# A change to a kernel

A Trainium2 kernel in raw Bass. Each change is traced through the code before it is run; then its result is given, and at the end why.

## The inputs

From the reference program:

~~~python
kernel_name = 'mk_adj_preln_d4_adj_r2_fb45a6'
~~~

The reference program's inputs, by name, type and shape:

~~~text
x: float32 [8, 1024, 128]
adj: int32 [8, 1024, 1024]
L0_gnn_W: float32 [256, 128]
L0_gnn_b: float32 [128]
L1_gnn_W_msg: float32 [128, 128]
L1_gnn_W_upd: float32 [128, 128]
L1_gnn_bias: float32 [128]
L2_gnn_W: float32 [128, 128]
L2_gnn_a: float32 [1, 256]
L3_gnn_W: float32 [128, 128]
L3_gnn_a: float32 [1, 256]
~~~

## The kernel

This version passes the check below. Parts that the changes do not touch are left out, as marked.

~~~python
from contextlib import ExitStack
import numpy as np
import concourse.bass as bass
from concourse import mybir
DT = mybir.dt
ALU = mybir.AluOpType
ACT = mybir.ActivationFunctionType
AX = mybir.AxisListType
B, N, C = 8, 1024, 128
# ... lines 10 to 22 stand in the diff
    x_v = x.rearrange("b (t p) c -> b p t c", p=P)
    out_v = out.rearrange("b (t p) c -> b p t c", p=P)
    adj_v = adj.rearrange("b (t p) m -> b p t m", p=P)
    table = [nc.dram_tensor(f"h0_table{i}", [ROWS, C], f32, kind="Internal").ap() for i in range(2)]
    ctx = ExitStack()
    with ctx:
        def sb(name, shape, dt=f32):
            return ctx.enter_context(nc.sbuf_tensor(name, shape, dt))
        def ps(name, shape, dt=f32):
            return ctx.enter_context(nc.psum_tensor(name, shape, dt))
# ... lines 33 to 46 stand in the diff
        zrow = sb("zrow", [1, C])
        w0_s = sb("w0_s", [P, 2, C])
        w1m_s, w1u_s, w2_s, w3_s = (sb(n, [P, C]) for n in ("w1m_s", "w1u_s", "w2_s", "w3_s"))
        w2t, w3t = sb("w2t", [P, C]), sb("w3t", [P, C])
# ... lines 51 to 83 stand in the diff
        split3 = sb("split3", [P, T, 3], bf16)
# ... lines 85 to 93 stand in the diff
        rsum = sb("rsum", [P, T])
        mean_s = sb("mean_s", [P, C])
        ps_d = ps("ps_d", [P, N])
        ps_z = ps("ps_z", [P, 2, HALF])
        ps_t = [ps(f"ps_t{i}", [P, N], f16) for i in range(2)]
        ps_zb = ps_z[0:6, 1, :].bitcast(bf16)
        s_w = sem("s_w")
        s_iota = sem("s_iota")
# ... lines 102 to 104 left out
        s_wsd = sem("s_wsd")
        s_wsc = sem("s_wsc")
# ... lines 107 to 113 stand in the diff
        s_idx = sem("s_idx")
        s_rows = [sem(f"s_rows{i}") for i in range(2)]
        s_pool = sem("s_pool")
# ... lines 117 to 126 left out
        s_hi, s_rest, s_mid, s_lo = sem("s_hi"), sem("s_rest"), sem("s_mid"), sem("s_lo")
# ... lines 128 to 134 stand in the diff
        s_sp = sem("s_sp")
# ... lines 136 to 139 left out
        s_peak = sem("s_peak")
        s_z = sem("s_z")
# ... lines 142 to 150 left out
        s_chain = sem("s_chain")
        block = ctx.enter_context(nc.Block())
        def over_graphs(eng, lead0, body, last):
            lead0()
            body(0, 0, None)
            with eng.Fori(0, (B - 2) // 2) as k:
                body(2 * k + 1, 1, 2 * k)
                body(2 * k + 2, 0, 2 * k + 1)
            body(B - 1, 1, B - 2)
            last()
        @block.sync
        def _(sp):
            for dst, src in ((w0_s[:, :, :], w0.rearrange("(k p) c -> p k c", p=P)), (w1m_s[:, :], w1m),
                             (w1u_s[:, :], w1u), (w2_s[:, :], w2), (w3_s[:, :], w3)):
                sp.dma_start(dst, src).then_inc(s_w, 16)
            for dst, src in ((a2_s, a2), (a3_s, a3)):
                sp.dma_start(dst[:, :], src.rearrange("a (k c) -> (a c) k", k=2), allow_slow_non_contiguous=True).then_inc(s_w, 16)
# ... lines 168 to 184 stand in the diff
            def lead0():
# ... lines 186 to 243 stand in the diff
            A_.activation(w2t[:, :], ps_d[:, 0:P], ACT.Copy).then_inc(s_wc, 1)
            A_.activation(w3t[:, :], ps_d[:, P:2 * P], ACT.Copy).then_inc(s_wc, 1)
# ... lines 246 to 261 stand in the diff
                act.wait_ge(s_pv, 2 * d + layer - 1)
                A_.activation(vmat[:, :, 0:C], ps_d[:, :].rearrange("p (t c) -> p t c", t=T), ACT.Copy)\
                  .then_inc(s_vm, 1)
            def exps(d, layer, half, m):
                one = layer == 2
# ... lines 267 to 270 left out
                slot = u % 2
                k1, k2 = (-1.0, -SLOPE) if one else (1.0, 1.0)
                act.wait_ge(s_z, zbase + (u + 1 if one else 2 * u + 1))
                A_.activation(e_s[half][:, m, :], ps_z[:, slot if one else 0, :], ACT.Exp, scale=k1,
                              bias=bias1[:, m:m + 1]).then_inc(s_e, 1)
                if not one:
# ... lines 277 to 283 stand in the diff
                    q = half * (T // 2) + n
# ... lines 285 to 327 stand in the diff
            def mark(ins):
                ins.then_inc(s_chain, 1)
                done[0] += 1
            def step(ins):
                mark(ins)
                dve.wait_ge(s_chain, done[0])
            def clear():
# ... lines 335 to 348 stand in the diff
            mark(V.tensor_scalar(mask_neg[:, :], ident[:, :], -MASK_GAIN, None, ALU.mult))
# ... lines 350 to 355 stand in the diff
            def norm(src, dst):
                for t in range(T):
                    mark(V.bn_stats(st[:, t, :], src[:, t, :]))
                dve.wait_ge(s_chain, done[0])
                for t in range(T):
                    mark(V.bn_aggr(mv[:, t, :], st[:, t, :]))
                dve.wait_ge(s_chain, done[0])
                step(V.tensor_scalar(var[:, :], mv[:, :, 1], EPS, None, ALU.add))
                step(V.tensor_scalar(y0[:, :].bitcast(i32), var[:, :].bitcast(i32), -0.5, 1597463007.0, ALU.mult, ALU.add))
                for _ in range(3):
                    step(V.scalar_tensor_tensor(t0[:, :], y0[:, :], -0.5, y0[:, :], ALU.mult, ALU.mult))
                    step(V.tensor_tensor(t0[:, :], t0[:, :], var[:, :], ALU.mult))
                    step(V.scalar_tensor_tensor(y0[:, :], t0[:, :], 1.5, y0[:, :], ALU.add, ALU.mult))
                for t in range(T - 1):
                    mark(V.tensor_scalar(dst[:, t, :], src[:, t, :], mv[:, t, 0:1], y0[:, t:t + 1],
                                         ALU.subtract, ALU.mult))
                t = T - 1
                return V.tensor_scalar(dst[:, t, :], src[:, t, :], mv[:, t, 0:1], y0[:, t:t + 1],
# ... lines 374 to 393 stand in the diff
                dve.wait_ge(s_pt, d + 1)
                V.tensor_copy(pool_t[:, :], ps_z[:, :, :]).then_inc(s_poolt, 1)
# ... lines 396 to 399 left out
                mark(V.scalar_tensor_tensor(x_s[:, :, :], upd[:, :, :], 0.0, x_s[:, :, :], ALU.max, ALU.add))
                dve.wait_ge(s_chain, done[0])
# ... lines 402 to 408 stand in the diff
                dve.wait_ge(s_mid, d + 1)
                V.tensor_tensor(lo[:, :, :], rest[:, :, :], mid[:, :, :], ALU.subtract).then_inc(s_lo, 1)
                dve.wait_ge(s_up, d + 1)
# ... lines 412 to 418 stand in the diff
                for t in range(T):
                    mark(V.scalar_tensor_tensor(upd[:, t, :], ps_z[:, t // 4, (t % 4) * C:(t % 4 + 1) * C],
                                                rdeg[:, t:t + 1], upd[:, t, :], ALU.mult, ALU.add))
                dve.wait_ge(s_chain, done[0])
                step(V.scalar_tensor_tensor(x_s[:, :, :], upd[:, :, :], 0.0, x_s[:, :, :], ALU.max, ALU.add))
            def parts(col, dst, at):
                step(V.tensor_copy(dst[:, :, at], col))
                step(V.tensor_tensor(left[:, :], col, dst[:, :, at], ALU.subtract))
                step(V.tensor_copy(dst[:, :, at + 1], left[:, :]))
                return V.tensor_tensor(dst[:, :, at + 2], left[:, :], dst[:, :, at + 1], ALU.subtract)
# ... lines 429 to 440 stand in the diff
                    step(V.tensor_scalar(left[:, :], att[:, :, C], 0.0, None, ALU.is_equal))
                    step(V.tensor_tensor(rsum[:, :], att[:, :, C], left[:, :], ALU.add))
# ... lines 443 to 452 left out
            def layer2_end(d):
                attended(d, 2)
                V.tensor_scalar(upd[:, :, :], att[:, :, 0:C], 0.0, None, ALU.min).then_inc(s_neg, 1)
# ... lines 456 to 472 stand in the diff
                step(V.tensor_scalar(zmax[:, :], wmax[:, :], -1.0, least[:, 0:1], ALU.add, ALU.add))
                step(V.tensor_tensor(zmax[:, :], zmax[:, :], sd[:, :, 0], ALU.add))
                step(V.scalar_tensor_tensor(peak[:, :], zmax[:, :], SLOPE, zmax[:, :], ALU.mult, ALU.max))
                mark(V.tensor_tensor(ucol[:, :], sd[:, :, 0], peak[:, :], ALU.subtract))
                V.scalar_tensor_tensor(vcol[:, :], sd[:, :, 0], SLOPE, peak[:, :], ALU.mult, ALU.subtract).then_inc(s_peak, 1)
                dve.wait_ge(s_peak, d + 1)
                dve.wait_ge(s_chain, done[0])
                step(parts(ucol[:, :], split6, 0))
                parts(vcol[:, :], split6, 3).then_inc(s_sp, 1)
            def layer3_end(d):
# ... lines 483 to 485 left out
                for t in range(T):
                    i = V.scalar_tensor_tensor(x_s[:, t, :], mean_s[:, :], empty[:, t:t + 1], x_s[:, t, :],
                                               ALU.mult, ALU.add)
                    if t < T - 1:
                        mark(i)
                    else:
# ... lines 492 to 555 stand in the diff
        def _(pe):
            mm = nc.tensor.matmul
            pe.wait_ge(s_w, 16 * 9)
            pe.wait_ge(s_const, 1)
            nc.tensor.transpose(ps_d[:, 0:P], w2_s[:, :], ident[:, :]).then_inc(s_wt, 1)
            nc.tensor.transpose(ps_d[:, P:2 * P], w3_s[:, :], ident[:, :]).then_inc(s_wt, 1)
            pe.wait_ge(s_wc, 2)
            mm(ps_d[:, 0:2], w2t[:, :], a2_s[:, :], start=True, stop=True).then_inc(s_wsd, 1)
            mm(ps_d[:, 2:4], w3_s[:, :], a3_s[:, :], start=True, stop=True).then_inc(s_wsd, 1)
            pe.wait_ge(s_wsc, 2)
            def transposes(src, dst):
                for t in range(T):
                    last = nc.tensor.transpose(dst(t), src[:, t, :], ident[:, :])
                return last
            def to_d(t):
# ... lines 571 to 580 stand in the diff
                for t in range(T):
# ... lines 582 to 595 stand in the diff
                pe.wait_ge(s_htc, 3 * d + layer)
            def project(dst, w):
# ... lines 598 to 612 stand in the diff
                h_transposes(d, layer)
                for t in range(T):
                    mm(ps_z[:, 0, 2 * t:2 * t + 2], h_t[:, t * P:(t + 1) * P], wsd, start=True, stop=True)
                project(to_d, w).then_inc(s_pv, 1)
            def part_rows(value, split, n):
                pe.wait_ge(s_sp, value)
                for t in range(T):
# ... lines 620 to 629 stand in the diff
                    pe.wait_ge(s_em, 32 * d + (layer - 2) * 16 + (half + 1) * T)
                o = 16 * d + (layer - 2) * 8 + q
                if q >= 2:
                    pe.wait_ge(s_oc, o - 1)
                for m in range(T):
# ... lines 635 to 669 stand in the diff
                    sums(d, 3, 1, n)
                pe.wait_ge(s_oc, 16 * d + 15)
# ... lines 672 to 687 stand in the diff
    import concourse.bacc as bacc
# ... lines 689 to 699 left out
~~~

## The check

Each version is built for the chip and then run in the instruction-level simulator with its race detector on. The run must end, and the outputs must be finite and agree with the reference within bounds. A version can fail by a data race, a semaphore race, a deadlock, NaN or inf, wrong values, a read of memory that it has not written, or a refusal by the build. The simulator fills memory that was never written with NaN and refuses most reads of bytes that still belong to an earlier tile.

## Change 1, to the kernel above

~~~diff
--- before.py
+++ after.py
@@ -10,13 +10,19 @@
 P = 128
 T = N // P
 S = 25
-ROUNDS = (S + 7) // 8
+SLOTS = S
+ROUNDS = (SLOTS + 7) // 8
+K8 = 8 * ROUNDS
+MEM = 4
+Q = N // MEM
+PAT = 2 ** MEM
+CODE = 128
 HALF = N // 2
 SLOPE = 0.2
 EPS = 1e-5
 FP8_BIG = 2.0 ** 15
 MASK_GAIN = 2.0 ** 85
-ROWS = N + 1
+ROWS = Q * PAT + 1
 def build(nc, x, adj, w0, b0, w1m, w1u, b1, w2, a2, w3, a3, out):
     f32, f16, bf16, i32, u32, fp8 = DT.float32, DT.float16, DT.bfloat16, DT.int32, DT.uint32, DT.float8e5
     V, A_, G = nc.vector, nc.scalar, nc.gpsimd
@@ -33,14 +39,20 @@
         def sem(name):
             return ctx.enter_context(nc.semaphore(name))
         part_i = sb("part_i", [P, P], i32)
-        col_i = sb("col_i", [P, N], i32)
+        group_i = sb("group_i", [P, Q], i32)
+        member_i = sb("member_i", [P, 32], i32)
         part = sb("part", [P, P])
         ident = sb("ident", [P, P])
         ident16 = sb("ident16", [P, P], f16)
         mask_pos = sb("mask_pos", [P, P], bf16)
         mask_neg = sb("mask_neg", [P, P], bf16)
         identb = sb("identb", [P, P], bf16)
-        desc = sb("desc", [P, N], f16)
+        group = sb("group", [P, Q], f16)
+        member = sb("member", [P, 32])
+        weigh = sb("weigh", [P, 32], f16)
+        weigh_f = sb("weigh_f", [P, 32])
+        first_row = sb("first_row", [P, P], f16)
+        keep = sb("keep", [P, T, K8])
         sel_a = sb("sel_a", [P, P], bf16)
         sel_b = sb("sel_b", [P, P], bf16)
         inv_n = sb("inv_n", [P, P])
@@ -51,33 +63,47 @@
         a2_s, a3_s = sb("a2_s", [P, 2]), sb("a3_s", [P, 2])
         w2sd, w3sd = sb("w2sd", [P, 2]), sb("w3sd", [P, 2])
         b0_s, b1_s = sb("b0_s", [P, C]), sb("b1_s", [P, C])
-        adj_s = [sb(f"adj_s{i}", [P, T, N], f16) for i in range(2)]
-        mask = sb("mask", [P, T, N], fp8)
+        adj_s = sb("adj_s", [P, T, N], f16)
+        adj_l = sb("adj_l", [P, 4, N], f16)
+        adj_t = [sb(f"adj_t{i}", [P, T, N], f16) for i in range(2)]
+        mask = [sb(f"mask{i}", [P, T, N], fp8) for i in range(2)]
         x_lead = sb("x_lead", [P, T, C])
         x_s = sb("x_s", [P, T, C])
-        h0 = [sb(f"h0_{i}", [P, T, C]) for i in range(2)]
-        vals = sb("vals", [P, N], f16)
-        top = sb("top", [P, 8 * ROUNDS], f16)
-        idx = [sb(f"idx{i}", [P, 8 * ROUNDS], u32) for i in range(2)]
-        rows = [sb(f"rows{i}", [P, S, C]) for i in range(2)]
+        h0 = sb("h0", [P, T, C])
+        subsets = [sb(f"subsets{g}", [P, PAT, C]) for g in range(2)]
+        code_s = [sb(f"code_s{i}", [P, Q]) for i in range(2)]
+        code = sb("code", [P, Q])
+        top = sb("top", [P, T, K8])
+        topi = sb("topi", [P, T, K8], i32)
+        cum = sb("cum", [P, T, K8])
+        idx = [sb(f"idx{i}", [P, T, K8], u32) for i in range(2)]
+        rows = [sb(f"rows{i}", [P, SLOTS, C]) for i in range(2)]
         pool = sb("pool", [P, T, C])
-        pool_t = sb("pool_t", [P, N])
         h = sb("h", [P, T, C])
         h_t = sb("h_t", [P, N])
-        upd = sb("upd", [P, T, C])
-        hi, mid, lo = (sb(n, [P, T, C], bf16) for n in ("hi", "mid", "lo"))
-        rest = sb("rest", [P, T, C])
         vmat = sb("vmat", [P, T, C + 1])
         att = sb("att", [P, T, C + 1])
         e_s = [sb(f"e_s{i}", [P, T, HALF]) for i in range(2)]
-        e_two = [sb(f"e_two{i}", [P, HALF]) for i in range(2)]
-        rel = sb("rel", [P, N])
+        e_two = sb("e_two", [P, 2, HALF])
+        rel = e_two[:, :, :].rearrange("p a n -> p (a n)")
+        def in_e(i, k, dt=f32):
+            flat = e_s[i][:, :, :].rearrange("p t n -> p (t n)").bitcast(dt)
+            return flat[:, k * N:(k + 1) * N].rearrange("p (t c) -> p t c", t=T)
+        h0_d = in_e(0, 0)
+        pool_t = in_e(0, 1).rearrange("p t c -> p (t c)")
+        upd = in_e(1, 0)
+        rest = in_e(1, 1)
+        hi, mid, lo = (in_e(1, k, bf16) for k in (4, 5, 6))
+        def in_h(k):
+            flat = h[:, :, :].rearrange("p t c -> p (t c)").bitcast(i32)
+            return flat[:, k * T * K8:(k + 1) * T * K8].rearrange("p (t k) -> p t k", t=T)
+        subset, count, over, less = (in_h(k) for k in range(4))
         st = sb("st", [P, T, 6])
         mv = sb("mv", [P, T, 2])
         y0 = sb("y0", [P, T])
         t0 = sb("t0", [P, T])
         var = sb("var", [P, T])
-        degsum = sb("degsum", [P, T])
+        degsum = [sb(f"degsum{i}", [P, T]) for i in range(2)]
         rdeg = sb("rdeg", [P, T])
         sd = sb("sd", [P, T, 2])
         bias1, bias2 = sb("bias1", [P, T]), sb("bias2", [P, T])
@@ -85,9 +111,7 @@
         split6 = sb("split6", [P, T, 6], bf16)
         left = sb("left", [P, T])
         left2 = sb("left2", [P, T])
-        row_s = sb("row_s", [P, N], bf16)
-        row_r = sb("row_r", [P, N], bf16)
-        row_uv = sb("row_uv", [P, N], bf16)
+        row = sb("row", [P, N], bf16)
         least = sb("least", [P, 1])
         wmax, zmax, peak, ucol, vcol, empty = (sb(n, [P, T]) for n in
                                                ("wmax", "zmax", "peak", "ucol", "vcol", "empty"))
@@ -107,7 +131,14 @@
         s_zero = sem("s_zero")
         s_xl = sem("s_xl")
         s_xs = sem("s_xs")
-        s_adj = [sem(f"s_adj{i}") for i in range(2)]
+        s_adj = sem("s_adj")
+        s_lead = [sem(f"s_lead{i}") for i in range(2)]
+        s_lt = sem("s_lt")
+        s_at = sem("s_at")
+        s_code = sem("s_code")
+        s_codes = sem("s_codes")
+        s_coded = sem("s_coded")
+        s_h0d = sem("s_h0d")
         s_gate = sem("s_gate")
         s_h0 = sem("s_h0")
         s_tab = sem("s_tab")
@@ -128,7 +159,6 @@
         s_upd = sem("s_upd")
         s_msg = sem("s_msg")
         s_x1 = sem("s_x1")
-        s_tr = sem("s_tr")
         s_mask = sem("s_mask")
         s_pv = sem("s_pv")
         s_vm = sem("s_vm")
@@ -168,17 +198,20 @@
             for dst, src in ((b0_s, b0), (b1_s, b1)):
                 sp.dma_start(dst[:, :], src.rearrange("(a c) -> a c", a=1).broadcast_to([P, C])).then_inc(s_w, 16)
             def lead(b):
-                sp.wait_ge(s_h0, b)
-                sp.dma_start(x_lead[:, :, :], x_v[b]).then_inc(s_xl, 16)
+                sp.wait_ge(s_h0, 2 * b)
+                sp.dma_start(x_lead[:, :, :], x[b].rearrange("(p t) c -> p t c", t=T)).then_inc(s_xl, 16)
             def put_table(b, par):
-                sp.wait_ge(s_h0, b + 1)
-                sp.sem_inc(s_gate, 1)
-                if not (isinstance(b, int) and b < 2):
-                    sp.wait_ge(s_pool, T * (b - 1))
-                sp.dma_start(table[par][0:N, :].rearrange("(t p) c -> p t c", p=P), h0[par][:, :, :]).then_inc(s_tab, 16)
-            def dense_in(d):
+                for g in range(2):
+                    sp.wait_ge(s_h0, 2 * b + g + 1)
+                    sp.dma_start(table[par][0:Q * PAT, :].rearrange("(p g r) c -> g p (r c)", g=2, r=PAT)[g],
+                                 subsets[g][:, :, :]).then_inc(s_tab, 16)
+            def dense_in(d, par):
                 sp.wait_ge(s_out, 16 * d + 16)
                 sp.dma_start(x_s[:, :, :], x_v[d]).then_inc(s_xs, 16)
+                sp.wait_ge(s_tab, 32 * d + 32)
+                single = table[par][0:Q * PAT, :].rearrange("(t a r) c -> r a t c", a=P // MEM, r=PAT)
+                for m in range(MEM):
+                    sp.dma_start(h0_d[m:P:MEM], single[PAT // 2 >> m]).then_inc(s_h0d, 16)
             def dense_out(d):
                 sp.wait_ge(s_y, d + 1)
                 sp.dma_start(out_v[d], x_s[:, :, :]).then_inc(s_out, 16)
@@ -186,58 +219,75 @@
                 sp.sem_inc(s_out, 16)
                 sp.wait_ge(s_const, 1)
                 for i in range(2):
-                    sp.dma_start(table[i][N:ROWS, :], zrow[:, :]).then_inc(s_zero, 16)
+                    sp.dma_start(table[i][Q * PAT:ROWS, :], zrow[:, :]).then_inc(s_zero, 16)
                 lead(0)
                 put_table(0, 0)
             def body(b, par, d):
                 if d is not None:
-                    dense_in(d)
+                    dense_in(d, 1 - par)
                 if not (isinstance(b, int) and b == B - 1):
                     lead(b + 1)
                     put_table(b + 1, 1 - par)
                 if d is not None:
                     dense_out(d)
             def last():
-                dense_in(B - 1)
+                dense_in(B - 1, 1)
                 dense_out(B - 1)
             over_graphs(sp, lead0, body, last)
             sp.wait_ge(s_out, 16 * B + 16)
         @block.gpsimd
         def _(gp):
             G.iota(part_i[:, :], [[0, P]], base=0, channel_multiplier=1).then_inc(s_iota, 1)
-            G.iota(col_i[:, :], [[-1, N]], base=N, channel_multiplier=0).then_inc(s_iota, 1)
+            G.iota(group_i[:, :], [[-CODE, Q]], base=CODE * Q, channel_multiplier=0).then_inc(s_iota, 1)
+            G.iota(member_i[:, :], [[-MEM, 32]], base=0, channel_multiplier=1).then_inc(s_iota, 1)
             G.memset(ident[:, :], 0.0).then_inc(s_iota, 1)
-            gp.wait_ge(s_iota, 3)
+            gp.wait_ge(s_iota, 4)
             G.affine_select(out=ident[:, :], in_=ident[:, :], compare_op=ALU.not_equal, fill=1.0, base=0,
                             pattern=[[-1, P]], channel_multiplier=1).then_inc(s_iota, 1)
             def gate():
                 gp.sem_inc(s_gate, 1)
-            def load_adj(b, par):
-                gp.dma_start(adj_s[par][:, :, :], adj_v[b]).then_inc(s_adj[par], 16)
-            def gather(b, b_par, t):
+            def load_pair(b, i):
+                gp.dma_start(adj_l[:, i % 2 * 2:i % 2 * 2 + 2, :], adj_v[b][:, 2 * i:2 * i + 2, :])\
+                  .then_inc(s_lead[i % 2], 16)
+            def gather(b, par, t):
                 slot = t % 2
-                gp.wait_ge(s_idx, T * b + t + 1)
                 if not (isinstance(b, int) and T * b + t < 2):
                     gp.wait_ge(s_pool, T * b + t - 1)
+                    gate()
+                for r in range(SLOTS):
+                    gp.indirect_dma_start(rows[slot][:, r, :], None, table[par],
+                                          bass.IndirectOffsetOnAxis(ap=idx[par][:, t, r:r + 1], axis=0))\
+                      .then_inc(s_rows[slot], 16)
+            def pairs(b, i):
+                if not (isinstance(b, int) and b == 0 and i < 2):
+                    gp.wait_ge(s_lt, T * b + 2 * i - 2)
+                    gate()
+                load_pair(b, i)
+            def body(b, par, d):
+                more = not (isinstance(b, int) and b == B - 1)
+                if d is not None:
+                    gp.wait_ge(s_peak, d)
+                    gate()
+                    gp.dma_start(adj_s[:, :, :], adj_v[d]).then_inc(s_adj, 16)
+                if more:
+                    pairs(b + 1, 0)
+                    pairs(b + 1, 1)
+                gp.wait_ge(s_tab, 32 * b + 32)
                 gate()
-                for r in range(S):
-                    gp.indirect_dma_start(rows[slot][:, r, :], None, table[b_par],
-                                          bass.IndirectOffsetOnAxis(ap=idx[slot][:, r:r + 1], axis=0))\
-                      .then_inc(s_rows[slot], 16)
-            def body(b, par, d):
-                gp.wait_ge(s_tab, 16 * b + 16)
+                gp.wait_ge(s_idx, b + 1)
                 gate()
                 for t in range(T):
                     gather(b, par, t)
-                    if t == T - 2 and not (isinstance(b, int) and b == B - 1):
-                        if d is not None:
-                            gp.wait_ge(s_peak, d + 1)
-                            gate()
-                        load_adj(b + 1, 1 - par)
+                    if more and t in (1, 2):
+                        pairs(b + 1, t + 1)
             def lead0():
-                load_adj(0, 0)
                 gp.wait_ge(s_zero, 32)
-            over_graphs(gp, lead0, body, lambda: None)
+                for i in range(4):
+                    pairs(0, i)
+            def last():
+                gp.wait_ge(s_peak, B - 1)
+                gp.dma_start(adj_s[:, :, :], adj_v[B - 1]).then_inc(s_adj, 16)
+            over_graphs(gp, lead0, body, last)
         @block.scalar
         def _(act):
             act.wait_ge(s_wt, 2)
@@ -246,16 +296,28 @@
             act.wait_ge(s_wsd, 2)
             A_.activation(w2sd[:, :], ps_d[:, 0:2], ACT.Copy).then_inc(s_wsc, 1)
             A_.activation(w3sd[:, :], ps_d[:, 2:4], ACT.Copy).then_inc(s_wsc, 1)
-            def masks(d):
+            def lead_tile(b, par, k):
+                if k < T:
+                    act.wait_ge(s_lt, T * b + k + 1)
+                    A_.activation(adj_t[par][:, :, k * P:(k + 1) * P],
+                                  ps_t[k % 2][:, :].rearrange("p (j n) -> p j n", j=T), ACT.Copy).then_inc(s_at, 1)
+                if k > 0:
+                    act.wait_ge(s_code, T * b + k)
+                    if k > 2:
+                        act.sem_inc(s_gate, 1)
+                        act.wait_ge(s_coded, T * b + k - 2)
+                    A_.activation(code_s[(k - 1) % 2][:, :], ps_t[(k - 1) % 2][:, :].bitcast(f32)[:, Q:2 * Q],
+                                  ACT.Copy).then_inc(s_codes, 1)
+            def masks(b, par):
+                act.wait_ge(s_at, T * b + T)
+                act.sem_inc(s_gate, 1)
                 for m in range(T):
-                    act.wait_ge(s_tr, T * d + m + 1)
-                    act.sem_inc(s_gate, 1)
-                    A_.activation(mask[:, m, :], ps_t[m % 2][:, :], ACT.Copy, scale=FP8_BIG, bias=-FP8_BIG, saturate=False,
-                                  accum_out=degsum[:, m:m + 1]).then_inc(s_mask, 1)
+                    A_.activation(mask[par][:, m, :], adj_t[par][:, m, :], ACT.Copy, scale=FP8_BIG, bias=-FP8_BIG,
+                                  saturate=False, accum_out=degsum[par][:, m:m + 1]).then_inc(s_mask, 1)
             def relu_t(d, layer):
                 act.wait_ge(s_ht, 3 * d + layer)
                 A_.activation(h_t[:, :], ps_d[:, :], ACT.Relu).then_inc(s_htc, 1)
-            def rows_of(n, value, row, count):
+            def rows_of(n, value):
                 act.wait_ge(s_spt, value)
                 A_.activation(row[0:n, :], ps_zb[0:n, :], ACT.Copy).then_inc(s_row, 1)
             def vmats(d, layer):
@@ -277,7 +339,7 @@
                     act.wait_ge(s_z, zbase + 2 * u + 2)
                 if u >= 2:
                     act.wait_ge(s_em, tile - 1)
-                A_.activation(e_two[slot][:, :], ps_z[:, slot if one else 1, :], ACT.Exp, scale=k2,
+                A_.activation(e_two[:, slot, :], ps_z[:, slot if one else 1, :], ACT.Exp, scale=k2,
                               bias=bias2[:, m:m + 1]).then_inc(s_e, 1)
             def sums(d, layer, half):
                 for n in range(T // 2):
@@ -285,43 +347,58 @@
                     act.wait_ge(s_o, 16 * d + (layer - 2) * 8 + q + 1)
                     A_.activation(att[:, q, :], ps_d[:, (q % 2) * HALF:(q % 2) * HALF + C + 1], ACT.Copy)\
                       .then_inc(s_oc, 1)
-            def attention(d, layer):
+            def attention(d, layer, b, par):
                 for m in range(T):
                     exps(d, layer, 0, m)
+                    if m in (1, 5) and b is not None and (layer == 2 or m < 6):
+                        lead_tile(b, par, (2 if layer == 2 else 6) + m // 4)
                 for m in range(T):
                     exps(d, layer, 1, m)
+                    if b is not None and (m == 1 or m == 5 and layer == 2):
+                        lead_tile(b, par, (4 if layer == 2 else 8) + m // 4)
                     if m % 2 == 1:
                         n = m // 2
                         act.wait_ge(s_o, 16 * d + (layer - 2) * 8 + n + 1)
                         A_.activation(att[:, n, :], ps_d[:, (n % 2) * HALF:(n % 2) * HALF + C + 1], ACT.Copy)\
                           .then_inc(s_oc, 1)
                 sums(d, layer, 1)
-            def dense(d):
+            def dense(d, b, par):
                 act.wait_ge(s_pt, d + 1)
                 A_.activation(h_t[:, :], ps_d[:, :], ACT.Copy).then_inc(s_h0t, 1)
-                masks(d)
+                if b is not None:
+                    lead_tile(b, par, 0)
                 relu_t(d, 1)
                 act.wait_ge(s_hm, d + 1)
                 A_.activation(hi[:, :, :], ps_z[:, :, :], ACT.Copy).then_inc(s_hi, 1)
                 act.wait_ge(s_rest, d + 1)
                 A_.activation(mid[:, :, :], rest[:, :, :], ACT.Copy).then_inc(s_mid, 1)
+                if b is not None:
+                    lead_tile(b, par, 1)
                 relu_t(d, 2)
                 vmats(d, 2)
-                rows_of(3, 3 * d + 1, row_s, 3)
-                attention(d, 2)
+                rows_of(3, 3 * d + 1)
+                attention(d, 2, b, par)
                 act.wait_ge(s_neg, d + 1)
                 A_.activation(upd[:, :, :], upd[:, :, :], ACT.Exp).then_inc(s_exp, 1)
                 relu_t(d, 3)
                 vmats(d, 3)
-                rows_of(3, 3 * d + 2, row_r, 3)
-                rows_of(6, 3 * d + 3, row_uv, 6)
-                attention(d, 3)
+                rows_of(3, 3 * d + 2)
+                rows_of(6, 3 * d + 3)
+                attention(d, 3, b, par)
                 act.wait_ge(s_mean, d + 1)
                 A_.activation(mean_s[:, :], ps_d[:, 0:C], ACT.Copy).then_inc(s_meanc, 1)
             def body(b, par, d):
+                masks(b, par)
+                more = not (isinstance(b, int) and b == B - 1)
                 if d is not None:
-                    dense(d)
-            over_graphs(act, lambda: None, body, lambda: dense(B - 1))
+                    dense(d, b + 1 if more else None, 1 - par)
+                else:
+                    for k in range(T + 1):
+                        lead_tile(b + 1, 1 - par, k)
+            def lead0():
+                for k in range(T + 1):
+                    lead_tile(0, 0, k)
+            over_graphs(act, lead0, body, lambda: dense(B - 1, None, None))
         @block.vector
         def _(dve):
             done = [0]
@@ -335,14 +412,18 @@
                 dve.wait_ge(s_chain, done[0])
                 dve.sem_clear(s_chain)
                 done[0] = 0
-            dve.wait_ge(s_iota, 4)
+            dve.wait_ge(s_iota, 5)
             mark(V.memset(zrow[:, :], 0.0))
             mark(V.memset(inv_n[:, :], 1.0 / N))
             mark(V.memset(vmat[:, :, C:C + 1], 1.0))
-            for row in (row_s, row_r, row_uv):
-                mark(V.memset(row[:, :], 0.0))
+            mark(V.memset(row[:, :], 0.0))
             mark(V.tensor_copy(part[:, :], part_i[:, :]))
-            mark(V.tensor_copy(desc[:, :], col_i[:, :]))
+            mark(V.tensor_copy(group[:, :], group_i[:, :]))
+            mark(V.tensor_copy(member[:, :], member_i[:, :]))
+            mark(V.memset(keep[:, :, 0:1], 0.0))
+            mark(V.memset(keep[:, :, 1:K8], 1.0))
+            for g in range(2):
+                mark(V.memset(subsets[g][:, 0, :], 0.0))
             mark(V.tensor_copy(ident16[:, :], ident[:, :]))
             mark(V.tensor_copy(identb[:, :], ident[:, :]))
             mark(V.tensor_scalar(mask_pos[:, :], ident[:, :], MASK_GAIN, None, ALU.mult))
@@ -350,6 +431,12 @@
             dve.wait_ge(s_chain, done[0])
             mark(V.tensor_scalar(sel_a[:, :], part[:, :], 3.0, None, ALU.is_lt))
             step(V.tensor_scalar(sel_b[:, :], part[:, :], 3.0, None, ALU.is_ge))
+            mark(V.tensor_scalar(first_row[:, :], part[:, :], 1.0, None, ALU.is_lt))
+            step(V.tensor_scalar(weigh_f[:, :], member[:, :], 0.0, 24.0, ALU.is_equal, ALU.mult))
+            for m in range(1, MEM):
+                step(V.tensor_scalar(weigh[:, :], member[:, :], float(m), 16.0 + (PAT // 2 >> m), ALU.is_equal, ALU.mult))
+                step(V.tensor_tensor(weigh_f[:, :], weigh_f[:, :], weigh[:, :], ALU.add))
+            step(V.tensor_copy(weigh[:, :], weigh_f[:, :]))
             step(V.scalar_tensor_tensor(sel_b[:, :], part[:, :], 6.0, sel_b[:, :], ALU.is_lt, ALU.mult))
             V.memset(left[:, :], 0.0).then_inc(s_const, 1)
             dve.wait_ge(s_w, 16 * 9)
@@ -374,20 +461,45 @@
                                        ALU.subtract, ALU.mult)
             def lead(b, par):
                 dve.wait_ge(s_xl, 16 * b + 16)
-                step(norm(x_lead, h0[par]))
-                V.tensor_scalar(h0[par][:, :, :], h0[par][:, :, :], 0.0, None, ALU.max).then_inc(s_h0, 1)
-            def indices(b, par, t):
-                if t == 0:
-                    dve.wait_ge(s_adj[par], (b // 2 + 1) * 16 if isinstance(b, int) else (b - par) * 8 + 16)
-                dve.wait_ge(s_rows[t % 2], 16 * S * (T // 2 * b + t // 2))
-                step(V.tensor_tensor(vals[:, :], adj_s[par][:, t, :], desc[:, :], ALU.mult))
+                step(norm(x_lead, h0))
+                if not (isinstance(b, int) and b == 0):
+                    dve.wait_ge(s_tab, 32 * b)
+                for g in range(2):
+                    sub = subsets[g]
+                    for m in range(MEM):
+                        mark(V.tensor_scalar(sub[:, PAT // 2 >> m, :], h0[:, MEM * g + m, :], 0.0, None, ALU.max))
+                    dve.wait_ge(s_chain, done[0])
+                    step(V.tensor_tensor(sub[:, 3, :], sub[:, 1, :], sub[:, 2, :], ALU.max))
+                    step(V.tensor_tensor(sub[:, 5:8, :], sub[:, 1:4, :], sub[:, 4:5, :].broadcast_to([P, 3, C]), ALU.max))
+                    V.tensor_tensor(sub[:, 9:16, :], sub[:, 1:8, :], sub[:, 8:9, :].broadcast_to([P, 7, C]), ALU.max)\
+                     .then_inc(s_h0, 1)
+            def tops(b, t):
+                dve.wait_ge(s_codes, T * b + t + 1)
+                V.scalar_tensor_tensor(code[:, :], ps_t[t % 2][:, :].bitcast(f32)[:, 0:Q], 0.0, code_s[t % 2][:, :],
+                                       ALU.is_gt, ALU.mult).then_inc(s_coded, 1)
+                dve.wait_ge(s_coded, T * b + t + 1)
+                dve.sem_inc(s_gate, 1)
                 for r in range(ROUNDS):
-                    step(V.max(top[:, 8 * r:8 * r + 8], vals[:, :]))
+                    step(V.max(top[:, t, 8 * r:8 * r + 8], code[:, :]))
                     if r < ROUNDS - 1:
-                        step(V.match_replace(vals[:, :], top[:, 8 * r:8 * r + 8], vals[:, :], 0.0))
-                V.tensor_scalar(idx[t % 2][:, :], top[:, :], -1.0, float(N), ALU.mult, ALU.add).then_inc(s_idx, 1)
+                        step(V.match_replace(code[:, :], top[:, t, 8 * r:8 * r + 8], code[:, :], 0.0))
+            def indices(b, par):
+                step(V.tensor_copy(topi[:, :, :], top[:, :, :]))
+                mark(V.tensor_scalar(subset[:, :, :], topi[:, :, :], PAT - 1, None, ALU.bitwise_and))
+                step(V.tensor_scalar(count[:, :, :], topi[:, :, :], 4, 7, ALU.arith_shift_right, ALU.bitwise_and))
+                mark(V.tensor_scalar(topi[:, :, :], topi[:, :, :], 3, 0xFFF0, ALU.arith_shift_right, ALU.bitwise_and))
+                step(V.tensor_tensor_scan(cum[:, :, :].rearrange("p t k -> p (t k)"), keep[:, :, :].rearrange("p t k -> p (t k)"),
+                                          count[:, :, :].rearrange("p t k -> p (t k)"), 0.0, ALU.mult, ALU.add))
+                for i in range(1, MEM + 1):
+                    step(V.tensor_scalar(over[:, :, :], cum[:, :, :], float(S + i), None, ALU.is_ge))
+                    step(V.tensor_tensor(less[:, :, :], subset[:, :, :], over[:, :, :], ALU.subtract))
+                    step(V.tensor_tensor(subset[:, :, :], subset[:, :, :], less[:, :, :], ALU.bitwise_and))
+                step(V.tensor_scalar(topi[:, :, :], topi[:, :, :], -1.0, float(Q * PAT), ALU.mult, ALU.add))
+                if not (isinstance(b, int) and b < 2):
+                    dve.wait_ge(s_pool, T * (b - 1))
+                V.tensor_tensor(idx[par][:, :, :], topi[:, :, :], subset[:, :, :], ALU.add).then_inc(s_idx, 1)
             def pooled(b, t):
-                dve.wait_ge(s_rows[t % 2], 16 * S * (T // 2 * b + t // 2 + 1))
+                dve.wait_ge(s_rows[t % 2], 16 * SLOTS * (T // 2 * b + t // 2 + 1))
                 V.tensor_reduce(pool[:, t, :], rows[t % 2][:, :, :].rearrange("p r c -> p c r"), AX.X, ALU.max)\
                  .then_inc(s_pool, 1)
             def layer0(d):
@@ -402,7 +514,7 @@
             def normed(d, layer):
                 norm(x_s, h).then_inc(s_h, 1)
                 dve.wait_ge(s_chain, done[0])
-            def layer1(d):
+            def layer1(d, par):
                 dve.wait_ge(s_hi, d + 1)
                 V.tensor_tensor(rest[:, :, :], ps_z[:, :, :].rearrange("p a (t c) -> p (a t) c", t=T // 2), hi[:, :, :],
                                 ALU.subtract).then_inc(s_rest, 1)
@@ -412,7 +524,7 @@
                 step(V.tensor_tensor(upd[:, :, :], ps_d[:, :].rearrange("p (t c) -> p t c", t=T),
                                      b1_s[:, None, :].broadcast_to([P, T, C]), ALU.add))
                 dve.wait_ge(s_mask, T * d + T)
-                step(V.tensor_scalar(rdeg[:, :], degsum[:, :], 1.0 / FP8_BIG, float(N), ALU.mult, ALU.add))
+                step(V.tensor_scalar(rdeg[:, :], degsum[par][:, :], 1.0 / FP8_BIG, float(N), ALU.mult, ALU.add))
                 step(V.tensor_scalar(rdeg[:, :], rdeg[:, :], 1.0, None, ALU.max))
                 step(V.reciprocal(rdeg[:, :], rdeg[:, :]))
                 dve.wait_ge(s_msg, d + 1)
@@ -429,12 +541,14 @@
             def logits(d, layer):
                 dve.wait_ge(s_pv, 2 * d + layer - 1)
                 step(V.tensor_copy(sd[:, :, :], ps_z[:, 0, 0:2 * T].rearrange("p (t k) -> p t k", k=2)))
-            def combine(d, layer):
+            def combine(d, layer, b):
                 for u in range(2 * T):
                     half, m = u // T, u % T
                     dve.wait_ge(s_e, 64 * d + (layer - 2) * 32 + 2 * u + 2)
-                    V.tensor_tensor(e_s[half][:, m, :], e_s[half][:, m, :], e_two[u % 2][:, :],
+                    V.tensor_tensor(e_s[half][:, m, :], e_s[half][:, m, :], e_two[:, u % 2, :],
                                     ALU.min if layer == 2 else ALU.max).then_inc(s_em, 1)
+                    if b is not None and u % 4 == 1 and (layer == 2 or u < 12):
+                        tops(b, (1 if layer == 2 else 5) + u // 4)
             def attended(d, layer):
                 dve.wait_ge(s_oc, 16 * d + (layer - 1) * 8)
                 if layer == 2:
@@ -456,17 +570,18 @@
                 dve.wait_ge(s_exp, d + 1)
                 step(V.scalar_tensor_tensor(upd[:, :, :], att[:, :, 0:C], 0.0, upd[:, :, :], ALU.max, ALU.add))
                 step(V.scalar_tensor_tensor(x_s[:, :, :], upd[:, :, :], -1.0, x_s[:, :, :], ALU.add, ALU.add))
-            def layer3_peaks(d, par):
+            def layer3_peaks(d):
                 logits(d, 3)
                 mark(V.tensor_copy(bias1[:, :], sd[:, :, 1]))
                 mark(V.tensor_scalar(bias2[:, :], sd[:, :, 1], SLOPE, None, ALU.mult))
                 parts(sd[:, :, 1], split3, 0).then_inc(s_sp, 1)
                 dve.wait_ge(s_rb, d + 1)
                 step(V.tensor_reduce(least[:, :], ps_d[:, :], AX.X, ALU.min))
-                step(V.tensor_scalar(rel[:, :], ps_d[:, :], least[:, 0:1], 1.0, ALU.subtract, ALU.add))
-                for t in range(T):
-                    mark(V.tensor_tensor_reduce(out=e_s[t // 4][:, 2 * (t % 4):2 * (t % 4) + 2, :], in0=adj_s[par][:, t, :],
-                                                in1=rel[:, :], scale=1.0, scalar=0.0, op0=ALU.mult,
+                step(V.tensor_scalar(rel, ps_d[:, :], least[:, 0:1], 1.0, ALU.subtract, ALU.add))
+                dve.wait_ge(s_adj, 16 * d + 16)
+                for t in range(T):
+                    mark(V.tensor_tensor_reduce(out=e_s[t // 4][:, 2 * (t % 4):2 * (t % 4) + 2, :], in0=adj_s[:, t, :],
+                                                in1=rel, scale=1.0, scalar=0.0, op0=ALU.mult,
                                                 op1=ALU.max, accum_out=wmax[:, t:t + 1]))
                 dve.wait_ge(s_chain, done[0])
                 mark(V.tensor_scalar(empty[:, :], wmax[:, :], 0.5, None, ALU.is_lt))
@@ -492,64 +607,57 @@
                         i.then_inc(s_y, 1)
                 dve.wait_ge(s_chain, done[0])
             def body(b, par, d):
-                last = isinstance(b, int) and b == B - 1
+                more = not (isinstance(b, int) and b == B - 1)
+                nxt = b + 1 if more else None
                 if d is None:
                     for t in range(T):
-                        if t >= 2:
-                            pooled(b, t - 2)
-                            indices(b, par, t)
-                    pooled(b, T - 2)
+                        tops(nxt, t)
+                    for t in range(T - 2):
+                        pooled(b, t)
                 else:
                     layer0(d)
                     normed(d, 1)
-                    layer1(d)
+                    layer1(d, 1 - par)
+                    if more:
+                        tops(nxt, 0)
                     pooled(b, 0)
-                    indices(b, par, 2)
                     normed(d, 2)
                     pooled(b, 1)
-                    indices(b, par, 3)
                     layer2_logits(d)
-                    combine(d, 2)
+                    combine(d, 2, nxt)
                     pooled(b, 2)
-                    indices(b, par, 4)
                     layer2_end(d)
                     normed(d, 3)
                     pooled(b, 3)
-                    indices(b, par, 5)
-                    layer3_peaks(d, 1 - par)
+                    layer3_peaks(d)
                     pooled(b, 4)
-                    indices(b, par, 6)
-                    combine(d, 3)
+                    combine(d, 3, nxt)
                     pooled(b, 5)
-                    indices(b, par, 7)
                     layer3_end(d)
-                    pooled(b, 6)
-                if not last:
-                    lead(b + 1, 1 - par)
-                    indices_lead(b + 1, 1 - par, 0)
+                if more:
+                    indices(nxt, 1 - par)
+                    lead(nxt, 1 - par)
+                pooled(b, T - 2)
                 pooled(b, T - 1)
-                if not last:
-                    indices(b + 1, 1 - par, 1)
                 clear()
-            def indices_lead(b, par, t):
-                indices(b, par, t)
             def lead0():
+                for t in range(T):
+                    tops(0, t)
+                indices(0, 0)
                 lead(0, 0)
-                indices(0, 0, 0)
-                indices(0, 0, 1)
                 clear()
             def finish():
                 d = B - 1
                 layer0(d)
                 normed(d, 1)
-                layer1(d)
+                layer1(d, 1)
                 normed(d, 2)
                 layer2_logits(d)
-                combine(d, 2)
+                combine(d, 2, None)
                 layer2_end(d)
                 normed(d, 3)
-                layer3_peaks(d, 1)
-                combine(d, 3)
+                layer3_peaks(d)
+                combine(d, 3, None)
                 layer3_end(d)
             over_graphs(dve, lead0, body, finish)
         @block.tensor
@@ -571,10 +679,34 @@
                 return ps_d[:, t * P:(t + 1) * P]
             def to_z(t):
                 return ps_z[:, t // 4, (t % 4) * P:(t % 4 + 1) * P]
+            def lead_tile(b, par, k):
+                if k < T:
+                    if k % 2 == 0:
+                        i = k // 2
+                        pe.wait_ge(s_lead[i % 2], 32 * b + 16 * (i // 2) + 16)
+                    if k >= 2:
+                        pe.wait_ge(s_coded, T * b + k - 1)
+                    for j in range(T):
+                        last = nc.tensor.transpose(ps_t[k % 2][:, j * P:(j + 1) * P],
+                                                   adj_l[:, k % 4, j * P:(j + 1) * P], ident16[:, :])
+                    last.then_inc(s_lt, 1)
+                if k > 0:
+                    n = k - 1
+                    codes = ps_t[n % 2][:, :].bitcast(f32)
+                    pe.wait_ge(s_at, T * b + n + 1)
+                    for j in range(T):
+                        at = adj_t[par][:, j, n * P:(n + 1) * P]
+                        mm(codes[:, 32 * j:32 * j + 32], at, weigh[:, :], start=True, stop=True)
+                    for j in range(T):
+                        at = adj_t[par][:, j, n * P:(n + 1) * P]
+                        mm(codes[:, Q + 32 * j:Q + 32 * j + 32], at, weigh[:, :], start=True, stop=False)
+                        last = mm(codes[:, Q + 32 * j:Q + 32 * j + 32], first_row[:, :], group[:, 32 * j:32 * j + 32],
+                                  start=False, stop=True)
+                    last.then_inc(s_code, 1)
             def layer0(d, par):
                 pe.wait_ge(s_pool, T * d + T)
-                pe.wait_ge(s_h0, d + 1)
-                transposes(h0[par], to_d)
+                pe.wait_ge(s_h0d, 64 * d + 64)
+                transposes(h0_d, to_d)
                 transposes(pool, to_z).then_inc(s_pt, 1)
                 pe.wait_ge(s_h0t, d + 1)
                 pe.wait_ge(s_poolt, d + 1)
@@ -582,14 +714,6 @@
                     mm(to_d(t), h_t[:, t * P:(t + 1) * P], w0_s[:, 0, :], start=True, stop=False)
                     last = mm(to_d(t), pool_t[:, t * P:(t + 1) * P], w0_s[:, 1, :], start=False, stop=True)
                 last.then_inc(s_p0, 1)
-            def masks(d, par):
-                for m in range(T):
-                    if m >= 2:
-                        pe.wait_ge(s_mask, T * d + m - 1)
-                    for n in range(T):
-                        last = nc.tensor.transpose(ps_t[m % 2][:, n * P:(n + 1) * P],
-                                                   adj_s[par][:, n, m * P:(m + 1) * P], ident16[:, :])
-                    last.then_inc(s_tr, 1)
             def h_transposes(d, layer):
                 pe.wait_ge(s_h, 3 * d + layer)
                 transposes(h, to_d).then_inc(s_ht, 1)
@@ -598,15 +722,16 @@
                 for t in range(T):
                     last = mm(dst(t), h_t[:, t * P:(t + 1) * P], w, start=True, stop=True)
                 return last
-            def layer1(d, par):
+            def layer1(d):
                 h_transposes(d, 1)
                 project(to_z, w1m_s[:, :]).then_inc(s_hm, 1)
                 project(to_d, w1u_s[:, :]).then_inc(s_up, 1)
+                pe.wait_ge(s_adj, 16 * d + 16)
                 pe.wait_ge(s_lo, d + 1)
                 for j in range(T):
                     for i in range(T):
                         for k, part_k in enumerate((hi, mid, lo)):
-                            last = mm(to_z(j), adj_s[par][:, i, j * P:(j + 1) * P], part_k[:, i, :],
+                            last = mm(to_z(j), adj_s[:, i, j * P:(j + 1) * P], part_k[:, i, :],
                                       start=(i == 0 and k == 0), stop=(i == T - 1 and k == 2))
                 last.then_inc(s_msg, 1)
             def attention_in(d, layer, w, wsd):
@@ -620,10 +745,10 @@
                     last = nc.tensor.transpose(ps_zb[0:n, t * P:(t + 1) * P], split[:, t, 0:n], identb[:, :])
                 last.then_inc(s_spt, 1)
                 pe.wait_ge(s_row, value)
-            def unit(slot, gain, sel, row, half, m):
+            def unit(par, slot, gain, sel, row, half, m):
                 at = slice(half * HALF, (half + 1) * HALF)
                 mm(ps_z[:, slot, :], sel[:, :], row[:, at], start=True, stop=False)
-                mm(ps_z[:, slot, :], gain[:, :], mask[:, m, at], start=False, stop=True).then_inc(s_z, 1)
+                mm(ps_z[:, slot, :], gain[:, :], mask[par][:, m, at], start=False, stop=True).then_inc(s_z, 1)
             def sums(d, layer, half, n):
                 q = half * (T // 2) + n
                 if n == 0:
@@ -635,35 +760,39 @@
                     last = mm(ps_d[:, (q % 2) * HALF:(q % 2) * HALF + C + 1], e_s[half][:, m, n * P:(n + 1) * P],
                               vmat[:, m, :], start=(m == 0), stop=(m == T - 1))
                 last.then_inc(s_o, 1)
-            def layer2(d):
+            def layer2(d, par, b):
                 attention_in(d, 2, w2_s[:, :], w2sd[:, :])
                 part_rows(3 * d + 1, split3, 3)
                 pe.wait_ge(s_vm, 2 * d + 1)
                 for u in range(2 * T):
                     if u >= 2:
                         pe.wait_ge(s_e, 64 * d + 2 * (u - 1))
-                    unit(u % 2, mask_neg, sel_a, row_s, u // T, u % T)
+                    unit(par, u % 2, mask_neg, sel_a, row, u // T, u % T)
+                    if b is not None and u % 4 == 1:
+                        lead_tile(b, par, 2 + u // 4)
                     if u >= T + 1 and u % 2 == 1:
                         sums(d, 2, 0, (u - T) // 2)
                 for n in range(T // 2):
                     sums(d, 2, 1, n)
-            def layer3(d):
+            def layer3(d, par, b):
                 attention_in(d, 3, w3t[:, :], w3sd[:, :])
                 part_rows(3 * d + 2, split3, 3)
                 pe.wait_ge(s_vm, 2 * d + 2)
                 for half in range(2):
                     last = mm(ps_d[:, half * HALF:(half + 1) * HALF], sel_a[:, :],
-                              row_r[:, half * HALF:(half + 1) * HALF], start=True, stop=True)
+                              row[:, half * HALF:(half + 1) * HALF], start=True, stop=True)
                 last.then_inc(s_rb, 1)
                 part_rows(3 * d + 3, split6, 6)
                 for u in range(2 * T):
                     e = 64 * d + 32 + 2 * u
                     if u >= 1:
                         pe.wait_ge(s_e, e - 1)
-                    unit(0, mask_pos, sel_a, row_uv, u // T, u % T)
+                    unit(par, 0, mask_pos, sel_a, row, u // T, u % T)
                     if u >= 1:
                         pe.wait_ge(s_e, e)
-                    unit(1, mask_pos, sel_b, row_uv, u // T, u % T)
+                    unit(par, 1, mask_pos, sel_b, row, u // T, u % T)
+                    if b is not None and u % 4 == 1 and u < 12:
+                        lead_tile(b, par, 6 + u // 4)
                     if u >= T + 1 and u % 2 == 1:
                         sums(d, 3, 0, (u - T) // 2)
                 for n in range(T // 2):
@@ -672,16 +801,26 @@
                 for m in range(T):
                     last = mm(ps_d[:, 0:C], inv_n[:, :], vmat[:, m, 0:C], start=(m == 0), stop=(m == T - 1))
                 last.then_inc(s_mean, 1)
-            def dense(d, par):
+            def dense(d, par, b):
                 layer0(d, par)
-                masks(d, par)
-                layer1(d, par)
-                layer2(d)
-                layer3(d)
+                if b is not None:
+                    lead_tile(b, par, 0)
+                layer1(d)
+                if b is not None:
+                    lead_tile(b, par, 1)
+                layer2(d, par, b)
+                layer3(d, par, b)
             def body(b, par, d):
+                more = not (isinstance(b, int) and b == B - 1)
                 if d is not None:
-                    dense(d, 1 - par)
-            over_graphs(pe, lambda: None, body, lambda: dense(B - 1, 1))
+                    dense(d, 1 - par, b + 1 if more else None)
+                else:
+                    for k in range(T + 1):
+                        lead_tile(b + 1, 1 - par, k)
+            def lead0():
+                for k in range(T + 1):
+                    lead_tile(0, 0, k)
+            over_graphs(pe, lead0, body, lambda: dense(B - 1, 1, None))
 _INS = ["x", "adj", "L0_gnn_W", "L0_gnn_b", "L1_gnn_W_msg", "L1_gnn_W_upd", "L1_gnn_bias", "L2_gnn_W",
         "L2_gnn_a", "L3_gnn_W", "L3_gnn_a"]
 def kernel(**inputs):
~~~

### Trace

1. Hunks in order.
- Constants: Q=256, PAT=16, K8=32, ROWS=4097.
- SBUF: `adj_l`, two `adj_t`, two `mask`, `subsets`, `code_s`, `code`. `h0_d`, `pool_t`, `upd`, `rest`, `hi/mid/lo` become views of `e_s`; index scratch is a view of `h`; one `row` replaces three.
- Semaphores: `s_lead[2]`, `s_lt`, `s_at`, `s_code`, `s_codes`, `s_coded`, `s_h0d` are new, `s_tr` goes.
- SP: table in two halves, `h0_d` read back from it.
- GpSimd: pair loads, moved gathers.
- ACT: `lead_tile`, masks from `adj_t`.
- DVE: `tops`, batched `indices`, reordered body.
- PE: `lead_tile` on `ps_t`, PE masks gone.

2. Space. Large SBUF items in bytes per partition:
- `adj_s` 16384, `adj_l` 8192, `adj_t` 32768, `mask` 16384.
- `x_lead`, `x_s`, `h0` 12288; `subsets` 16384; `code_s` and `code` 3072; `top`, `topi`, `cum` 3072; `idx` 2048.
- `rows` 25600; `pool`, `h`, `h_t` 12288; `vmat`, `att` 8256; `e_s` 32768; `e_two` 4096; `row` 2048; `mean_s` 512.

These make 196160. Constants and weights (`part_i` to `b1_s`) add 12512, giving 208672. Small tiles (`st`, `mv`, splits, columns) add about 1012: 209684. The Trainium skill gives about 208 KiB usable, 212992. It fits by about 3.2 KiB, small padding aside. PSUM is unchanged: 2+2+1+1 banks.

3. Operands. Does `tops` take two PSUM inputs? `in0` is `ps_t` and `in1` is `code_s` in SBUF, so only one. The code matmuls are f16 into f32 views; `group` holds multiples of 128 up to 32768, exact in f16. GpSimd touches no PSUM. `weigh` and `first_row` are written before `s_const`, and PE waits `s_const`.

4. `ps_t` handshake inside graph 0. PE at k transposes tile k into `ps_t[k%2]`, then writes the codes of tile k-1 into `ps_t[(k-1)%2]` after `s_at`. ACT copies the upper half (`s_codes`); DVE reads the lower half after it (`s_coded`). Reuse is guarded by `if k >= 2: pe.wait_ge(s_coded, T * b + k - 1)`: k=2 waits 1 (tile 0 read), k=5 waits 4, k=7 waits 6 (tile 5 read). Each trip in this range waits for the previous occupant of its bank.

5. Across graphs: is the guard present for k=0 and k=1 of graph 1? They skip it by `k >= 2`. In `lead0` PE runs `lead_tile(0,0,0..8)`; then `body(0,0,None)` runs `lead_tile(1,1,0)` with nothing between. Its only wait is `pe.wait_ge(s_lead[0], 32 + 0 + 16)`, 48. The previous contents are codes of tile 6 in `ps_t[0]` and tile 7 in `ps_t[1]`, whose readers finish at `s_coded` 7 and 8.

6. Can another edge imply `s_coded` 7? The last PE waits are `s_coded >= 6` at k=7 and `s_at >= 8` at k=8. ACT issues the eighth `s_at` at the head of its k=7 trip, before copying code 6; its previous trip waited only `s_coded >= 4`. `s_lead[0]` reaching 48 comes from `pairs(1,0)`, behind `gp.wait_ge(s_lt, 8 + 0 - 2)`, that is 6, incremented by PE itself. GpSimd's earlier waits are `s_iota`, `s_zero` and smaller `s_lt`. None includes DVE's read of tile 6 or 7.

7. Run it. When `s_coded` reaches 6, DVE starts tile 5's four `V.max` and three `match_replace`, each followed by a `step` wait. During that, PE does k=7, then k=8 after `s_at` 8, then eight transposes of tile (1,0) into `ps_t[0]`. The load for them could start at `s_lt` 6, so it may well have landed. DVE reads `ps_t[0][:, 0:Q]` in `tops(0,6)` only after tile 5's rounds. Next, k=1 transposes tile (1,1) into `ps_t[1]`, again without a wait, while `tops(0,7)` and ACT's copy of tile 7 still need it. PE write against ACT and DVE reads of one bank is unordered; the Trainium skill's PSUM page says such a same-bank meeting is a collision that hardware does not arbitrate.

8. Is the later graph boundary open as well? In body b with d=b-1, PE first runs `layer0(d)`, waiting `s_pool` at T*d+T. DVE's `pooled(d,7)` comes after all `tops` of graph d+1 in program order, and those waited on `s_coded`. That closes the steady state. The hole is the step from `lead0` to body 0.

9. Body 0 on GpSimd: `pairs(1,0)`, `pairs(1,1)`, gathers 0 and 1, `pairs(1,2)`, then gather 2, and only after it `pairs(1,3)`. Gather 2 waits `s_pool >= 1`. DVE's body with `d is None` runs `tops(1,0..7)` before any `pooled(0,0)`. `tops(1,6)` needs PE's k=6, which waits `s_lead[1] >= 32 + 16 + 16`, 64. Graph 0 gave 32 and `pairs(1,1)` 16, so 48; the last 16 need `pairs(1,3)`. The printed `s_pool` increment is in `pooled`. A cycle results: GpSimd waits on DVE, DVE on ACT and PE, PE on GpSimd.

10. Remaining places. `subsets` rewriting waits `s_tab` 32*b before graph b, closing the table read. `row` reuse in layer 3: `row` is rewritten after `s_spt`, which follows PE's earlier matmuls reading it, and PE matmuls complete in program order. The DMA read-back of `h0_d` waits both table halves, `32 * d + 32`.

11. Ranking. Two faults are certain from the printed waits: the unordered `ps_t` reuse at the start of graph 1, and the cycle at its tile 6. The bank reuse occurs at tiles 0 and 1, before PE can reach k=6, and no schedule supplies the missing edge. The race detector should therefore speak first; a stop on the cycle is the alternative if the race goes unreported.

Verdict before the run: it fails with a data race (chance of passing: 3 in 100).

### Result

The version failed with a data race.

~~~text
PsumBankConflict: PSUM bank conflict (core 0): PE WRITE(ps_t0) and the earlier Activation READ(ps_t0) both use PSUM bank 4, partitions 0-31, and nothing orders them: the earlier instruction is Activation instruction #19 and engine PE is only synchronized with Activation instructions through #18.
Prior Instruction I-2879 : ACT Activation wait:S[s_coded]>=5 out=[dt.float32@code_s0_set:[[256, 128], [1, 256]]] in=[dt.float32@ps_t0_set+256:[[512, 128], [1, 256]], 0, 1, 0] func=ActivationFunctionType.Copy  update:S[s_codes]++1
Current Instruction I-7353 :  PE Matmult wait:S[s_lead0]>=48 out=[dt.float16@ps_t0_set:[[1024, 128], [1, 128]]] in=[dt.float16@ident16_set:[[128, 128], [1, 128]], dt.float16@adj_l_set:[[4096, 128], [1, 128]]] start_tensor_calc=True stop_tensor_calc=True is_transpose=True tile_size=(128, 128) tile_position=(0, 0) 
~~~

## Trying a fix

Steps 5 to 7 found it: Activation #19 copies graph 0's tile 6 from `ps_t0` behind `s_coded` 5, while PE's first graph 1 transpose waits only `s_lead0` 48. The guard must also cover `k < 2`. Step 9's load cycle needs `pairs(1, 3)` ahead of gather 2.

~~~diff
--- before.py
+++ after.py
@@ -279,6 +279,8 @@
                 for t in range(T):
                     gather(b, par, t)
-                    if more and t in (1, 2):
-                        pairs(b + 1, t + 1)
+                    if more and t == 1:
+                        pairs(b + 1, 2)
+                    if more and t == (1 if d is None else 2):
+                        pairs(b + 1, 3)
             def lead0():
                 gp.wait_ge(s_zero, 32)
@@ -685,5 +687,5 @@
                         i = k // 2
                         pe.wait_ge(s_lead[i % 2], 32 * b + 16 * (i // 2) + 16)
-                    if k >= 2:
+                    if not (isinstance(b, int) and b == 0 and k < 2):
                         pe.wait_ge(s_coded, T * b + k - 1)
                     for j in range(T):
~~~

Graph 1's first two tiles now wait for `s_coded` 7 and 8, which also cover the ACT copies through `s_codes`, and the reuse of `code_s`. `pairs(1, 3)` needs only `s_lt` 12, so body 0 can finish `tops`. Later graphs keep their load order, and their added waits are already met. No space is added. The risk is a later fault in the many shared views or in the index arithmetic, neither yet reached past graph 1. Chance of passing: 74 in 100.

The patched version passed the check.

The pass confirms the two edits together; neither was run alone, so the cycle of step 9 was never seen as a stop, and nothing was run on a chip. The patch cures both faults. It gives up PE's head start on tiles 0 and 1 of graph 1 and, in body 0, issuing gather 2 before `pairs(1, 3)`. One wait for `s_coded` 8 at the end of PE's `lead0` would also supply the missing order.

## Why change 1 failed

Accesses by two engines to one PSUM bank in the same 32-partition quadrant must be ordered. Here PE's rewrite has to come after every read of the bank's last contents, by ACT as well as by DVE. The rule is in the message and the Trainium skill's PSUM page.

Before the change, `masks` also skipped its wait for m < 2, but `layer1` to `layer3` and the next `layer0` stood between two calls. Their waits on later ACT work, such as `s_htc`, covered ACT's reads of `ps_t`.

The load cycle breaks a second rule: on an in-order queue, a load that another engine needs must not stand behind a wait which only progress that itself needs this load can release.

A run on a chip may go wrong: that page says hardware does not arbitrate a PE write against an ACT read of one bank, and the codes could be overwritten.

The trace in hindsight. Steps 5 to 7 decided it, with step 6's eighth `s_at` ahead of the copy of code 6. Step 7 stressed DVE's read in `ps_t[0]`; the reported reader is ACT's copy, covered by the same missing wait.

Step 9's cycle also stands on recount: without the move, `s_lead[1]` stops at 48 of 64, gather 2 needs `s_pool` >= 1, and `pooled(0, 0)` follows `tops(1, 7)`. The failing run stopped before it.

To carry over. When a two-bank PSUM rotation runs on across an outer index, check that the first two trips of each later pass are ordered after all readers of the previous pass's last two tiles, by their own waits or by waits that stand between the passes. An exemption written on the inner index alone removes their own waits, so other waits must then supply the order, as `layer0` does from body 1 on.
